# A change to a kernel

A Trainium2 kernel in Tile. Each change is traced through the code before it is run; then its result is given, and at the end why.

## The inputs

From the reference program:

~~~python
kernel_name = 'mk_perceiver_d1_seqx_r4_3a2d67'
~~~

The reference program's inputs, by name, type and shape:

~~~text
x: float32 [64, 64, 256]
ctx_1024: float32 [64, 256, 256]
L0_xattn_Wq: float32 [256, 256]
L0_xattn_bq: float32 [256]
L0_xattn_Wk: float32 [256, 256]
L0_xattn_bk: float32 [256]
L0_xattn_Wv: float32 [256, 256]
L0_xattn_bv: float32 [256]
L0_xattn_Wo: float32 [256, 256]
L0_xattn_bo: float32 [256]
L0_attn_w_qkv: float32 [256, 768]
L0_attn_b_qkv: float32 [768]
L0_attn_w_out: float32 [256, 256]
L0_attn_b_out: float32 [256]
L0_ffn_w_gate: float32 [1024, 256]
L0_ffn_w_up: float32 [1024, 256]
L0_ffn_w_down: float32 [256, 1024]
~~~

## The kernel

This version passes the check below. Lines that stand in the diff are not repeated here, as marked.

~~~python
# ... lines 1 to 3 stand in the diff
from concourse import mybir
from concourse._compat import with_exitstack
F32 = mybir.dt.float32
BF16 = mybir.dt.bfloat16
AF = mybir.ActivationFunctionType
ALU = mybir.AluOpType
AX = mybir.AxisListType
PSUM = bass.MemoryType.PSUM
P = 128
D = 256
H = 16
E = D // H
KC = D // P
NJ = P // (2 * E)
B = 64
# ... lines 19 to 28 stand in the diff
NEG = -3.0e38
EPS = 1e-5
@with_exitstack
def tile_perceiver(ctx: ExitStack, tc: tile.TileContext, a: dict, out: bass.AP):
    nc = tc.nc
    order = ctx.enter_context(ExitStack())
    const = ctx.enter_context(tc.tile_pool(name="const", bufs=1))
    io = ctx.enter_context(tc.tile_pool(name="io", bufs=3))
    act = ctx.enter_context(tc.tile_pool(name="act", bufs=2))
    att = ctx.enter_context(tc.tile_pool(name="att", bufs=2))
    small = ctx.enter_context(tc.tile_pool(name="small", bufs=4))
    ps_sc = ctx.enter_context(tc.tile_pool(name="ps_sc", bufs=1, space=PSUM))
    ps_mm = ctx.enter_context(tc.tile_pool(name="ps_mm", bufs=4, space=PSUM))
    def mm_tile(name, dtype=F32):
        return ps_mm.tile([P, 512 if dtype == F32 else 1024], dtype, tag="mm", name=name)
    def constant(name, dtype=F32, eng=None):
        src = a[name]
        t = const.tile(list(src.shape), dtype, name=name)
# ... lines 47 to 54 stand in the diff
        nc.sync.dma_start(t, a["ctx"][bp])
        return t
    cTs = {0: load_ctx(0)}
    wT = {n: constant("w" + n, eng=nc.sync) for n in "kv"}
    bkc = constant("bk_c")
    xs = {0: load_x(0)}
    ident = constant("ident")
    wT["q"] = constant("wq", eng=nc.sync)
    par = constant("par")
    qpar = constant("qpar")
    bqc, bqkc = constant("bq_c"), constant("bqk_c")
    bqc, bqkc = constant("bq_c"), constant("bqk_c")
    sel = constant("sel", BF16)
    cTs[1] = load_ctx(1)
    wT["o"] = constant("wo", eng=nc.sync)
    causal = constant("causal")
    bvc, bv2c = constant("bv_c"), constant("bv2_c")
    brow = att.tile([P, 2, D], F32, tag="PT", name="brow")
    for i, name in enumerate(("bo_r", "bo2_r")):
        nc.scalar.dma_start(brow[:, i, :], a[name])
    xs[1] = load_x(1)
    wqkv = constant("wqkv", eng=nc.sync)
    wout = constant("wout", eng=nc.sync)
    ident16 = const.tile([P, P], BF16, name="ident16")
# ... lines 79 to 85 stand in the diff
    def query_bias(col, name):
        t = const.tile([P, KC, 2], F32, name=name)
        for hg in range(KC):
            nc.vector.tensor_scalar(t[:, hg, :], qpar, col[:, hg:hg + 1], None, ALU.mult)
        return t
    bqm, bqm2 = query_bias(bqc, "bqm"), query_bias(bqkc, "bqm2")
    def out_bias(w, vcol, brow, name):
        rep = att.tile([P, KC, P], F32, tag="PS", name=f"rep_{name}")
        nc.vector.tensor_copy(rep, vcol.unsqueeze(2).to_broadcast([P, KC, P]))
        pm = mm_tile(f"ob_{name}")
        for kc in range(KC):
            nc.tensor.matmul(pm[:, 0:D], rep[:, kc, :], w[:, kc, :], start=(kc == 0),
                             stop=(kc == KC - 1))
        t = const.tile([P, D], F32, name=name)
        nc.vector.tensor_tensor(t, pm[:, 0:D], brow, ALU.add)
        return t
    msl = []
    for i in range(2):
# ... lines 104 to 157 stand in the diff
        return pm
    def queries(w, bias, xnT, name, qm, hg):
        pm = features(w, hg * P, xnT, f"q_{name}_{hg}")
        for h in range(2):
            nc.scalar.activation(qm[:, hg, :, h, :], pm.rearrange("p (b q) -> p b q", q=T),
                                 AF.Identity, bias=bias[:, hg, h:h + 1], scale=qpar[:, h:h + 1])
    def keys(w, c0, bias, src, name, kT, hg):
        pm = features(w, c0 + hg * P, src, f"k_{name}_{hg}")
# ... lines 166 to 177 stand in the diff
            nc.tensor.matmul(pm[:, 0:D], yT[:, kc, i * P:(i + 1) * P], w[:, kc, :], start=(kc == 0),
# ... lines 179 to 189 stand in the diff
                nc.tensor.matmul(sc[:, j, hg * S:(hg + 1) * S],
                                 qm[r, hg, b, :, :].rearrange("p h q -> p (h q)"),
                                 kT[r, hg, k0:k0 + S], start=True, stop=True)
        nm = small.tile([P, NJ, KC], F32, tag="nm", name=f"nm_{n}")
        nc.vector.tensor_reduce(nm, sc.rearrange("p j (c s) -> p j c s", s=S), AX.X, ALU.max,
                                negate=True)
        ms = msl[n % 2]
        nc.vector.tensor_copy(ms[:, :, 0:KC], nm)
        nc.vector.tensor_tensor(nm, nm, ms[:, :, 0:KC], ALU.subtract)
        nc.vector.tensor_copy(ms[:, :, KC:2 * KC], nm)
        nc.vector.tensor_tensor(ms[:, :, 2 * KC:3 * KC], nm, ms[:, :, KC:2 * KC], ALU.subtract)
        return ms
    def max_rows(n, ms):
        pt = mm_tile(f"mtp_{n}", BF16)
        nc.tensor.transpose(pt[:, 0:P], ms.rearrange("p j s -> p (j s)"), ident16)
        mT = small.tile([P, P], BF16, tag="mT", name=f"mT_{n}", bufs=2)
# ... lines 206 to 212 stand in the diff
                r = slice(2 * E * j, 2 * E * (j + 1))
                nc.tensor.matmul(sc[:, j, hg * S:(hg + 1) * S], sel[r, hg, :],
                                 mT[r, :].unsqueeze(1).to_broadcast([2 * E, SC, P]),
                                 start=True, stop=False, skip_group_check=True)
            for c in range(SC):
                for j in range(NJ):
                    r = slice(2 * E * j, 2 * E * (j + 1))
                    o = hg * S + c * P
                    nc.tensor.matmul(sc[:, j, o:o + P], kT[r, hg, k0 + c * P:k0 + (c + 1) * P],
                                     qm[r, hg, b, :, :].rearrange("p h q -> p (h q)"),
                                     start=False, stop=True, skip_group_check=True)
        pT = att.tile([P, NJ, KC, SC, P], F32, tag="PT", name=f"PT_{n}")
        pS = att.tile([P, NJ, KC, P], F32, tag="PS", name=f"PS_{n}")
        for j in range(0, NJ, 2):
            nc.scalar.activation(pT[:, j:j + 2].rearrange("p j c k n -> p j (c k n)"), sc[:, j:j + 2, :],
                                 AF.Exp)
            nc.gpsimd.tensor_tensor(pS[:, j:j + 2], pT[:, j:j + 2, :, 0, :], pT[:, j:j + 2, :, 1, :],
                                    ALU.add)
        return pT, pS
    def cross_av(n, pT, pS, v, yT):
        av = mm_tile(f"av_{n}")
        for hg in range(KC):
            for c in range(SC):
                for j in range(NJ):
                    d0 = hg * P + 2 * E * j
                    nc.tensor.matmul(av[2 * E * j:2 * E * (j + 1), hg * P:(hg + 1) * P],
                                     v[:, (n % 2) * SC + c, d0:d0 + 2 * E], pT[:, j, hg, c, :],
                                     start=(c == 0), stop=(c == SC - 1))
        for hg in range(KC):
            for j in range(NJ):
                nc.tensor.matmul(av[2 * E * j:2 * E * (j + 1), D + hg * P:D + (hg + 1) * P],
                                 ones[:, 0:2 * E], pS[:, j, hg, :], start=True, stop=True)
        a4 = av.rearrange("p (c h q) -> p c h q", h=2, q=T)
        t = small.tile([P, 2 * KC, T], F32, tag="keep", name=f"keep_{n}", bufs=2)
        nc.scalar.activation(t, a4[:, :, 0, :], AF.Copy, scale=par[:, 0:1])
        leave(1, lambda: cross_out(n, a4, t, yT))
# ... lines 249 to 264 stand in the diff
            d["y"] = ln_rstd(d["mv"], nm)
        def norm():
            d["xn"] = ln_apply(xg, d["mv"], d["y"], nm)
        def turn(kc):
            if not kc:
                d["xnT"] = act.tile([P, KC, NT], F32, tag="xnT", name=f"xnT_{nm}")
            transposed(d["xn"], nm, d["xnT"], kc)
        def query(hg):
            if not hg:
                d["qm"] = act.tile([P, KC, G, 2, T], F32, tag="sqm", name=f"sqm_{g}", bufs=1)
            queries(wqkv, bqm2, d["xnT"], nm, d["qm"], hg)
        def key(hg):
            if not hg:
                d["kT"] = act.tile([P, KC, NT], F32, tag="skT", name=f"skT_{g}", bufs=1)
            keys(wqkv, D, bqkc[:, KC + hg:KC + hg + 1], d["xnT"], nm, d["kT"], hg)
        def value(i0):
            if not i0:
                d["v"] = act.tile([P, NI, D], F32, tag="sv", name=f"sv_{g}", bufs=1)
            values(wqkv, 2 * D, d["xnT"], nm, d["v"], i0)
        def scores(hg, j0):
            scs = [mm_tile(f"ssc_{g}_{hg}_{j0 + i}") for i in range(2)]
            for b in range(G):
                for h in range(2):
                    for i in range(2):
                        r = slice(2 * E * (j0 + i), 2 * E * (j0 + i + 1))
                        nc.tensor.matmul(scs[i][h * T:(h + 1) * T, b * T:(b + 1) * T],
                                         d["qm"][r, hg, b, h, :], d["kT"][r, hg, b * T:(b + 1) * T],
                                         start=True, stop=True)
            for i in range(2):
                leave(0, lambda i=i: masked(hg, j0 + i, scs[i]))
# ... lines 295 to 301 stand in the diff
            nc.gpsimd.tensor_tensor(t, t, mx.unsqueeze(2).to_broadcast([P, G, T]), ALU.subtract)
        def exps(hg, j0):
            for j in (j0, j0 + 1):
                nc.scalar.activation(s[hg, j], s[hg, j], AF.Exp)
        def normalise(hg, j0):
            for j in (j0, j0 + 1):
                leave(1, lambda j=j: divided(hg, j))
        def divided(hg, j):
            t = s[hg, j]
            tot = small.tile([P, G], F32, tag="stot", name=f"stot_{nm}_{hg}_{j}")
            nc.vector.reduce_sum(tot, t, axis=AX.X)
            nc.vector.reciprocal(tot, tot)
            nc.gpsimd.tensor_tensor(t, t, tot.unsqueeze(2).to_broadcast([P, G, T]), ALU.mult)
        def transpose(hg, j0):
            for j in (j0, j0 + 1):
                t = s.pop((hg, j))
                pt = mm_tile(f"stp_{g}_{hg}_{j}")
                for bp in range(G // 2):
                    nc.tensor.transpose(pt[:, bp * P:(bp + 1) * P],
                                        t[:, 2 * bp:2 * bp + 2, :].rearrange("p b k -> p (b k)"),
# ... lines 322 to 328 stand in the diff
            av = [mm_tile(f"sav_{g}_{hg}_{bl}") for bl in range(2)]
            for bp in range(G // 2):
                for bl in range(2):
                    r = slice(bl * T, (bl + 1) * T)
                    for j in range(NJ):
                        d0 = hg * P + 2 * E * j
                        nc.tensor.matmul(av[bl][2 * E * j:2 * E * (j + 1), bp * P:(bp + 1) * P],
# ... lines 336 to 342 stand in the diff
        def keep(hg, bl, a4, t):
            y4 = d["yT"][:, hg, :].rearrange("p (bp bl q) -> p bp bl q", bl=2, q=T)
            nc.vector.scalar_tensor_tensor(y4[:, :, bl, :], a4[:, :, 1, :], par[:, 1:2], t, ALU.mult,
# ... lines 346 to 369 stand in the diff
        nc.vector.tensor_reduce(amax, src, AX.X, ALU.max, apply_absolute_value=True)
        nc.vector.tensor_scalar(amax, amax, EPS, None, ALU.max)
        scale = small.tile([P, k], F32, tag=f"qscale{k}", name=f"qscale_{name}")
        nc.vector.reciprocal(scale, amax)
        nc.vector.tensor_scalar(scale, scale, 127.0, None, ALU.mult)
        unit = small.tile([P, k], F32, tag=f"qunit{k}", name=f"qunit_{name}")
        nc.vector.tensor_scalar(unit, amax, 1.0 / 127.0, None, ALU.mult)
# ... lines 377 to 382 stand in the diff
            d["y"] = ln_rstd(d["mv"], nm)
        def norm():
            d["xn"] = ln_apply(xg, d["mv"], d["y"], nm)
        def row_scales():
            leave(0, scale_rows)
        def scale_rows():
            scale, unit = row_scale(d["xn"], f"x{g}")
            u = d["u"] = small.tile([P, 2, NI], F32, tag="units", name=f"units_{g}", bufs=2)
            nc.vector.tensor_scalar(u[:, 0, :], unit, g_unit, None, ALU.mult)
            nc.vector.tensor_scalar(u[:, 1, :], unit, u_unit, None, ALU.mult)
            for i in range(NI):
                nc.vector.tensor_scalar(d["xn"][:, i, :], d["xn"][:, i, :], scale[:, i:i + 1], MAGIC,
                                        ALU.mult, ALU.add)
        def round_rows():
            d["q"] = act.tile([P, NI, D], BF16, tag="q", name=f"q_{nm}", bufs=1)
            nc.vector.tensor_scalar(d["q"], d["xn"], MAGIC, 127.0, ALU.subtract, ALU.min)
        def turn_rows():
            pt = mm_tile(f"qtp_{nm}", BF16)
            for i in range(NI):
                for kc in range(KC):
# ... lines 403 to 409 stand in the diff
                for kc in range(KC):
                    nc.tensor.matmul(pm, d["qT"][:, i, kc, :], w[:, kc, n0:n0 + 512],
                                     start=(kc == 0), stop=(kc == KC - 1))
            if not n0:
                h[i] = act.tile([P, 1, FF], F32, tag="h", name=f"h_{nm}_{i}")
            sl = act.tile([P, 512], F32, tag="silu", name=f"silu_{nm}_{i}_{n0}")
            nc.scalar.activation(sl, gate, AF.Silu, scale=d["u"][:, 0, i:i + 1])
            leave(1, lambda: nc.vector.scalar_tensor_tensor(
                h[i][:, 0, n0:n0 + 512], up, d["u"][:, 1, i:i + 1], sl, ALU.mult, ALU.mult))
        def scale_hidden(i):
            scs[i], units[i] = row_scale(h[i], f"h{nm}_{i}")
            nc.vector.tensor_tensor(units[i], units[i], d_unit, ALU.mult)
        def scale_up(i):
            nc.scalar.activation(h[i], h[i], AF.Identity, scale=scs[i], bias=magic)
        def subtract(i):
            hq = hqs[i] = act.tile([P, FF], BF16, tag="hq", name=f"hq_{nm}_{i}", bufs=1)
            nc.vector.tensor_scalar(hq, h[i][:, 0, :], MAGIC, 127.0, ALU.subtract, ALU.min)
        def turn_hidden(i):
            pt = mm_tile(f"hqtp_{nm}_{i}", BF16)
            for k in range(FC):
                nc.tensor.transpose(pt[:, k * P:(k + 1) * P], hqs[i][:, k * P:(k + 1) * P], ident16)
            t = hqs[i] = act.tile([P, FC, P], BF16, tag="hqT", name=f"hqT_{nm}_{i}")
            nc.scalar.copy(t.rearrange("p k n -> p (k n)"), pt)
        def down(i):
            pm = mm_tile(f"down_{nm}_{i}")
            for k in range(FC):
                nc.tensor.matmul(pm[:, 0:D], hqs[i][:, k, :], wd[:, k, :], start=(k == 0),
                                 stop=(k == FC - 1))
            leave(0, lambda: nc.vector.scalar_tensor_tensor(
                xg[:, i, :], pm[:, 0:D], units[i], xg[:, i, :], ALU.mult, ALU.add))
        def first_half(i):
            if i >= 3:
                turn_hidden(i - 3)
            if i >= 2 and i - 2 < NI:
                scale_up(i - 2)
                leave(1, lambda: subtract(i - 2))
            if i < NI:
                gate_up(i, 0)
        def second_half(i):
            if i < NI:
                gate_up(i, 512)
            if i >= 3:
                down(i - 3)
# ... lines 453 to 459 stand in the diff
            steps += [(True, 1, lambda i=i: first_half(i)), (True, 1, lambda i=i: second_half(i))]
        return steps + [(False, 1, store)]
    LEFT = 4
    streams = [[], []]
    count = [1, 1]
    ready = [0, 0]
    place = [0]
    later = []
    owner = [None]
    clock = [0]
    def leave(delay, f):
        later.append((clock[0] + delay, owner[0], f))
    def tick():
        clock[0] += 1
        flush()
    def flush(whose=None):
        go = [e for e in later if whose == "all" or e[0] <= clock[0] or (whose is not None and
                                                                        e[1] == whose)]
        later[:] = [e for e in later if e not in go]
        for _, _, f in go:
            f()
    def run(k):
        flush(k)
        owner[0] = k
        _, _, f = streams[k].pop(0)
        f()
# ... lines 486 to 494 stand in the diff
                run(k)
# ... lines 496 to 508 stand in the diff
        streams[k] += steps
        count[k] = len(steps)
    mvs = {}
# ... lines 512 to 529 stand in the diff
            if g:
                add_bias(xs[g], bo_r, 2 * hg)
            yield
    def project(bp, half):
        if half == 0:
            kTs[bp] = att.tile([P, KC, 2 * S], F32, tag="kT", name=f"kT_{bp}")
        if half < 2:
            keys(wT["k"], 0, bkc[:, half:half + 1], cTs[bp], f"a{bp}", kTs[bp], half)
        if half == 2:
            vs[bp] = att.tile([P, 2 * SC, D], F32, tag="v", name=f"v_{bp}")
        if half >= 2:
            values(wT["v"], 0, cTs[bp], f"a{bp}", vs[bp], 2 * (half - 2))
        if half == 3 and bp + 2 < B // 2:
            cTs[bp + 2] = load_ctx(bp + 2)
    order.enter_context(tc.manual_schedule(engines={
        mybir.EngineType.PE, mybir.EngineType.Activation, mybir.EngineType.DVE,
        mybir.EngineType.Pool}))
    first = prepare(0)
    for _ in range(3):
        next(first)
        flush()
    for half in range(4):
        project(0, half)
    for _ in first:
# ... lines 554 to 610 stand in the diff
    while streams[0]:
        fill()
        flush()
    begin(1, ffn(NG - 1, xs[NG - 1]))
    finish(1)
    order.close()
def _layouts(inputs):
    import ml_dtypes
    import numpy as np
    def f(name):
        return np.asarray(inputs[name], dtype=np.float32)
    def tiles(w):
        return w.reshape(w.shape[0] // P, P, w.shape[1]).transpose(1, 0, 2)
    def column(v):
        return v.reshape(-1, P).T
    def row(v):
        return np.broadcast_to(v, (P, v.shape[0]))
    bqkv = f("L0_attn_b_qkv")
    first = (np.arange(P) // E) % 2 == 0
    par = np.stack([first, ~first], 1).astype(np.float32)
    slot = np.arange(P) % 32
# ... lines 632 to 638 stand in the diff
        "qpar": par * E ** -0.5,
        "sel": np.broadcast_to(sel[:, :, None], (P, KC, P)).astype(ml_dtypes.bfloat16),
        "causal": np.where(np.arange(T)[None, :] <= q[:, None], 0.0, NEG).astype(np.float32),
        "bq_c": column(f("L0_xattn_bq")), "bk_c": column(f("L0_xattn_bk")),
        "bv_c": column(f("L0_xattn_bv")), "bo_r": row(f("L0_xattn_bo")),
        "bqk_c": column(bqkv[:2 * D]), "bv2_c": column(bqkv[2 * D:]),
        "bo2_r": row(f("L0_attn_b_out")),
        "wqkv": tiles(f("L0_attn_w_qkv")), "wout": tiles(f("L0_attn_w_out")),
        "wgate": tiles(f("L0_ffn_w_gate").T), "wup": tiles(f("L0_ffn_w_up").T),
        "wdown": tiles(f("L0_ffn_w_down").T),
    }
    for n in "qkvo":
        r["w" + n] = tiles(f("L0_xattn_W" + n).T)
    return {k: np.ascontiguousarray(v) for k, v in r.items()}
def kernel(**inputs):
    import concourse.bacc as _bacc
    import concourse.tile as _tile
    from concourse import mybir as _mybir
    from concourse.bass_utils import run_bass_kernel_spmd as _run
    nc = _bacc.Bacc("TRN2", target_bir_lowering=False, num_devices=1)
    arrays, args = {}, {}
    for name, arr in _layouts(inputs).items():
# ... lines 661 to 669 stand in the diff
~~~

## The check

Each version is built for the chip and then run in the instruction-level simulator with its race detector on. The run must end, and the outputs must be finite and agree with the reference within bounds. A version can fail by a data race, a semaphore race, a deadlock, NaN or inf, wrong values, a read of memory that it has not written, or a refusal by the build. The simulator fills memory that was never written with NaN and refuses most reads of bytes that still belong to an earlier tile. Tile gives a tile its slot at its first write; tiles of one tag take their slots in the order in which the code first writes them, while other ready work may be reordered; a deadlock over slots is found when the kernel is built.

## Change 1, to the kernel above

~~~diff
--- before.py
+++ after.py
@@ -1,3 +1,4 @@
+import itertools
 from contextlib import ExitStack
 import concourse.bass as bass
 import concourse.tile as tile
@@ -19,10 +20,11 @@
 T = 64
 S = 256
 SC = S // P
-G = 8
-NG = B // G
-NT = G * T
-NI = NT // P
+GB = (4, 4, 8, 8, 8, 8, 8, 6, 6, 4)
+NG = len(GB)
+FIRST = [sum(GB[:g]) for g in range(NG)]
+GROUP = [g for g in range(NG) for _ in range(GB[g])]
+MT = max(GB) * T // P
 FF = 1024
 FC = FF // P
 MAGIC = 12582912.0
@@ -47,8 +49,9 @@
         (eng or nc.scalar).dma_start(t, src)
         return t
     def load_x(g):
-        t = io.tile([P, NI, D], F32, tag="x", name=f"x_{g}", bufs=4)
-        nc.sync.dma_start(t, a["x"][g])
+        i0, ni = FIRST[g] * T // P, GB[g] * T // P
+        t = io.tile([P, ni, D], F32, tag="x", name=f"x_{g}", bufs=5)
+        nc.sync.dma_start(t, a["x"][:, i0:i0 + ni, :])
         return t
     def load_ctx(bp):
         t = io.tile([P, KC, 2 * S], F32, tag="cT", name=f"cT_{bp}", bufs=2)
@@ -79,7 +82,7 @@
     nc.vector.tensor_copy(ident16, ident)
     magic = const.tile([P, 1], F32, name="magic")
     nc.gpsimd.memset(magic, MAGIC)
-    mhalf = const.tile([P, NI], F32, name="mhalf")
+    mhalf = const.tile([P, MT], F32, name="mhalf")
     nc.gpsimd.memset(mhalf, -0.5)
     ones = const.tile([P, P], F32, name="ones")
     nc.gpsimd.memset(ones, 1.0)
@@ -104,54 +107,66 @@
         t = const.tile([P, NJ, 32], BF16, name=f"msl_{i}")
         nc.gpsimd.memset(t, 0.0)
         msl.append(t)
-    def load_quantised(name, ni, no, eng):
-        raw = att.tile([P, ni, no], F32, tag="PT", name=f"wffn_{name}")
-        eng.dma_start(raw, a["w" + name])
-        flat = raw.rearrange("p c d -> p (c d)")
-        part = small.tile([P, 1], F32, tag="wpart", name=f"wpart_{name}")
-        nc.vector.tensor_reduce(part, flat, AX.X, ALU.add, apply_absolute_value=True)
+    weights = {}
+    def quantised(name, ni, no):
+        t = const.tile([P, ni, no], BF16, name=f"wq_{name}")
+        unit = const.tile([P, 1], F32, name=f"unit_{name}")
+        weights[name] = t, unit
+        k = ni // 2
+        raw = [act.tile([P, FF], F32, tag="h", name=f"wffn_{name}_{i}") for i in range(2)]
+        for i in range(2):
+            nc.sync.dma_start(raw[i].rearrange("p (c d) -> p c d", d=no),
+                              a["w" + name][:, i * k:(i + 1) * k, :])
+        yield
+        part = small.tile([P, 2], F32, tag="wpart", name=f"wpart_{name}")
+        for i in range(2):
+            nc.vector.tensor_reduce(part[:, i:i + 1], raw[i], AX.X, ALU.add,
+                                    apply_absolute_value=True)
+        yield
         total = mm_tile(f"wtotal_{name}")
-        nc.tensor.matmul(total[:, 0:1], ones, part, start=True, stop=True)
-        unit = const.tile([P, 1], F32, name=f"unit_{name}")
+        for i in range(2):
+            nc.tensor.matmul(total[:, 0:1], ones, part[:, i:i + 1], start=(i == 0), stop=(i == 1))
         nc.vector.tensor_scalar(unit, total[:, 0:1], 1.0 / (P * ni * no), EPS, ALU.mult, ALU.max)
         scale = small.tile([P, 1], F32, tag="wscale", name=f"wscale_{name}")
         nc.vector.reciprocal(scale, unit)
-        nc.vector.tensor_scalar(flat, flat, scale, MAGIC, ALU.mult, ALU.add)
-        nc.vector.tensor_scalar(flat, flat, MAGIC + 1.0, MAGIC - 1.0, ALU.min, ALU.max)
-        t = const.tile([P, ni, no], BF16, name=f"wq_{name}")
-        nc.gpsimd.tensor_scalar(t.rearrange("p c d -> p (c d)"), flat, MAGIC, None, ALU.subtract)
-        return t, unit
+        for i in range(2):
+            yield
+            nc.vector.tensor_scalar(raw[i], raw[i], scale, MAGIC, ALU.mult, ALU.add)
+            nc.vector.tensor_scalar(raw[i], raw[i], MAGIC + 1.0, MAGIC - 1.0, ALU.min, ALU.max)
+            nc.gpsimd.tensor_scalar(t[:, i * k:(i + 1) * k, :].rearrange("p c d -> p (c d)"), raw[i],
+                                    MAGIC, None, ALU.subtract)
+        yield
     def ln_stats(src, name, mv, tiles):
         for i in tiles:
             st = small.tile([P, 6], F32, tag="st", name=f"st_{name}_{i}")
             nc.vector.bn_stats(st, src[:, i, :])
             nc.vector.bn_aggr(mv[:, i, :], st)
     def ln_rstd(mv, name):
-        var = small.tile([P, NI], F32, tag="var", name=f"var_{name}")
+        var = small.tile([P, mv.shape[1]], F32, tag="var", name=f"var_{name}")
         nc.gpsimd.tensor_scalar(var, mv[:, :, 1], EPS, None, ALU.add)
-        y = small.tile([P, NI], F32, tag="rstd", name=f"rstd_{name}")
-        nc.gpsimd.tensor_tensor(y, var, mhalf, ALU.pow)
-        t = small.tile([P, NI], F32, tag="newton", name=f"newton_{name}")
+        y = small.tile([P, mv.shape[1]], F32, tag="rstd", name=f"rstd_{name}")
+        nc.gpsimd.tensor_tensor(y, var, mhalf[:, 0:mv.shape[1]], ALU.pow)
+        t = small.tile([P, mv.shape[1]], F32, tag="newton", name=f"newton_{name}")
         nc.gpsimd.tensor_tensor(t, y, y, ALU.mult)
         nc.gpsimd.tensor_tensor(t, t, var, ALU.mult)
         nc.gpsimd.tensor_scalar(t, t, -0.5, 1.5, ALU.mult, ALU.add)
         nc.gpsimd.tensor_tensor(y, y, t, ALU.mult)
         return y
     def ln_apply(src, mv, y, name):
-        xn = act.tile([P, NI, D], F32, tag="xn", name=f"xn_{name}", bufs=2)
-        for i in range(NI):
+        xn = act.tile(list(src.shape), F32, tag="xn", name=f"xn_{name}", bufs=2)
+        for i in range(src.shape[1]):
             nc.vector.tensor_scalar(xn[:, i, :], src[:, i, :], mv[:, i, 0:1], y[:, i:i + 1],
                                     ALU.subtract, ALU.mult)
         return xn
-    def moments(name):
-        return small.tile([P, NI, 2], F32, tag="mv", name=f"mv_{name}")
+    def moments(name, ni):
+        return small.tile([P, ni, 2], F32, tag="mv", name=f"mv_{name}")
     def transposed(src, name, t, kc):
         pt = mm_tile(f"tp_{name}_{kc}")
-        for i in range(NI):
+        for i in range(src.shape[1]):
             nc.tensor.transpose(pt[:, i * P:(i + 1) * P], src[:, i, kc * P:(kc + 1) * P], ident)
-        nc.scalar.copy(t[:, kc, :], pt)
+        nc.scalar.copy(t[:, kc, :], pt[:, 0:t.shape[2]])
     def features(w, c0, src, name):
-        pm = mm_tile(name)
+        pm = mm_tile(name)[:, 0:src.shape[2]]
         for kc in range(KC):
             nc.tensor.matmul(pm, w[:, kc, c0:c0 + P], src[:, kc, :], start=(kc == 0),
                              stop=(kc == KC - 1))
@@ -166,12 +181,13 @@
         nc.scalar.activation(kT[:, hg, :], pm, AF.Identity, bias=bias)
     def values(w, c0, src, name, v, i0):
         pm = mm_tile(f"v_{name}_{i0}")
-        for i in range(2):
+        k = min(2, v.shape[1] - i0)
+        for i in range(k):
             for kc in range(KC):
                 nc.tensor.matmul(pm[:, i * D:(i + 1) * D],
                                  src[:, kc, (i0 + i) * P:(i0 + i + 1) * P],
                                  w[:, kc, c0:c0 + D], start=(kc == 0), stop=(kc == KC - 1))
-        nc.scalar.copy(v[:, i0:i0 + 2, :], pm.rearrange("p (i d) -> p i d", d=D))
+        nc.scalar.copy(v[:, i0:i0 + k, :], pm[:, 0:k * D].rearrange("p (i d) -> p i d", d=D))
     def add_projected(w, yT, xg, name, i):
         pm = mm_tile(f"o_{name}_{i}")
         for kc in range(KC):
@@ -179,11 +195,13 @@
                              stop=(kc == KC - 1))
         leave(0, lambda: nc.vector.tensor_tensor(xg[:, i, :], pm[:, 0:D], xg[:, i, :], ALU.add))
     def add_bias(xg, bias, i0):
-        nc.gpsimd.tensor_tensor(xg[:, i0:i0 + 2, :], xg[:, i0:i0 + 2, :],
-                                bias.unsqueeze(1).to_broadcast([P, 2, D]), ALU.add)
+        k = min(2, xg.shape[1] - i0)
+        if k > 0:
+            nc.gpsimd.tensor_tensor(xg[:, i0:i0 + k, :], xg[:, i0:i0 + k, :],
+                                    bias.unsqueeze(1).to_broadcast([P, k, D]), ALU.add)
     def scores_max(n, qm, kT):
         sc = ps_sc.tile([P, NJ, 512], F32, tag="sc", name=f"sc_{n}")
-        b, k0 = n % G, (n % 2) * S
+        b, k0 = n - FIRST[GROUP[n]], (n % 2) * S
         for hg in range(KC):
             for j in range(NJ):
                 r = slice(2 * E * j, 2 * E * (j + 1))
@@ -206,7 +224,7 @@
         nc.scalar.copy(mT, pt[:, 0:P])
         return mT
     def probabilities(n, qm, kT, mT):
-        b, k0 = n % G, (n % 2) * S
+        b, k0 = n - FIRST[GROUP[n]], (n % 2) * S
         sc = ps_sc.tile([P, NJ, 512], F32, tag="sc", name=f"scT_{n}")
         for hg in range(KC):
             for j in range(NJ):
@@ -249,16 +267,18 @@
     def cross_out(n, a4, t, yT):
         nc.vector.scalar_tensor_tensor(t, a4[:, :, 1, :], par[:, 1:2], t, ALU.mult, ALU.add)
         nc.vector.reciprocal(t[:, KC:, :], t[:, KC:, :])
-        b = n % G
+        b = n - FIRST[GROUP[n]]
         nc.vector.tensor_tensor(yT[:, :, b * T:(b + 1) * T], t[:, 0:KC, :], t[:, KC:, :], ALU.mult)
     def later_stats(src, name, mv, tiles):
         leave(0, lambda: ln_stats(src, name, mv, tiles))
     def self_attention(g, xg, yTa):
         nm = f"s{g}"
+        G, NI = GB[g], xg.shape[1]
+        NT = NI * P
         d, s, pTs = {}, {}, {}
         def add_cross(i):
             if not i:
-                d["mv"] = moments(nm)
+                d["mv"] = moments(nm, NI)
             add_projected(wT["o"], yTa, xg, f"a{g}", i)
             later_stats(xg, nm, d["mv"], (i,))
         def root():
@@ -295,7 +315,7 @@
         def masked(hg, j, sc):
             k = f"{nm}_{hg}_{j}"
             t = s[hg, j] = att.tile([P, G, T], F32, tag="s", name=f"s_{k}", bufs=4)
-            nc.vector.tensor_tensor(t, sc.rearrange("p (b k) -> p b k", k=T),
+            nc.vector.tensor_tensor(t, sc[:, 0:NT].rearrange("p (b k) -> p b k", k=T),
                                     causal.unsqueeze(1).to_broadcast([P, G, T]), ALU.add)
             mx = small.tile([P, G], F32, tag="smax", name=f"smax_{k}")
             nc.vector.tensor_reduce(mx, t, AX.X, ALU.max)
@@ -322,7 +342,7 @@
                                         ident)
                 pT = pTs[hg, j] = att.tile([P, G // 2, P], F32, tag="spT", name=f"spT_{g}_{hg}_{j}",
                                            bufs=4)
-                nc.scalar.copy(pT.rearrange("p b n -> p (b n)"), pt)
+                nc.scalar.copy(pT.rearrange("p b n -> p (b n)"), pt[:, 0:NT])
         def product(hg):
             if not hg:
                 d["yT"] = act.tile([P, KC, NT], F32, tag="yT", name=f"yT_{nm}", bufs=3)
@@ -336,7 +356,7 @@
                                          d["v"][r, bp, d0:d0 + 2 * E], pTs[hg, j][r, bp, :], start=True,
                                          stop=True)
             for bl in range(2):
-                a4 = av[bl].rearrange("p (bp h q) -> p bp h q", h=2, q=T)
+                a4 = av[bl][:, 0:NT].rearrange("p (bp h q) -> p bp h q", h=2, q=T)
                 t = small.tile([P, G // 2, T], F32, tag="skeep", name=f"skeep_{g}_{hg}_{bl}", bufs=2)
                 nc.scalar.activation(t, a4[:, :, 0, :], AF.Copy, scale=par[:, 0:1])
                 leave(1, lambda bl=bl, a4=a4, t=t: keep(hg, bl, a4, t))
@@ -346,24 +366,26 @@
                                            ALU.add)
         def add_self(i):
             if not i:
-                mvs[g] = moments(f"f{g}")
+                mvs[g] = moments(f"f{g}", NI)
             add_projected(wout, d["yT"], xg, nm, i)
             later_stats(xg, f"f{g}", mvs[g], (i,))
         def step(pe, lag, *calls):
             return pe, lag, lambda: [f(*k) for f, *k in calls]
         return [
-            *(step(True, 1, (add_cross, i)) for i in range(NI)), step(False, 1, (root,)),
-            step(False, 2, (norm,)), step(True, 1, (turn, 0)), step(True, 1, (turn, 1)),
+            *(step(True, min(i, 0), (add_cross, i)) for i in range(NI)), step(False, 1, (root,)),
+            step(False, 2, (norm,)), step(True, 1, (turn, 0)), step(True, 0, (turn, 1)),
             step(True, 1, (query, 0)),
-            step(True, 1, (key, 0)), step(True, 1, (query, 1)), step(True, 1, (key, 1)),
-            step(True, 1, (scores, 0, 0)), step(True, 1, (value, 0)), step(True, 1, (scores, 0, 2)),
-            step(True, 1, (value, 2), (exps, 0, 0)), step(False, 1, (normalise, 0, 0), (exps, 0, 2)),
-            step(True, 3, (transpose, 0, 0), (normalise, 0, 2)), step(True, 1, (scores, 1, 0)),
-            step(True, 2, (transpose, 0, 2)), step(True, 1, (scores, 1, 2)),
+            step(True, 0, (key, 0)), step(True, 0, (query, 1)), step(True, 0, (key, 1)),
+            step(True, 1, (scores, 0, 0)), step(True, 0, (value, 0)), step(True, 0, (scores, 0, 2)),
+            *([step(True, 1, (value, 2), (exps, 0, 0))] if NI > 2 else
+              [step(False, 1, (exps, 0, 0))]),
+            step(False, 1, (normalise, 0, 0), (exps, 0, 2)),
+            step(True, 3, (transpose, 0, 0), (normalise, 0, 2)), step(True, 0, (scores, 1, 0)),
+            step(True, 2, (transpose, 0, 2)), step(True, 0, (scores, 1, 2)),
             step(True, 1, (product, 0), (exps, 1, 0)), step(False, 1, (normalise, 1, 0), (exps, 1, 2)),
             step(True, 3, (transpose, 1, 0), (normalise, 1, 2)), step(False, 1, (add_bias, xg, bo2_r, 0)),
             step(True, 2, (transpose, 1, 2)), step(True, 1, (product, 1), (add_bias, xg, bo2_r, 2)),
-            *(step(True, 1, (add_self, i)) for i in range(NI))]
+            *(step(True, not i, (add_self, i)) for i in range(NI))]
     def row_scale(src, name):
         k = src.shape[1]
         amax = small.tile([P, k], F32, tag=f"amax{k}", name=f"amax_{name}")
@@ -377,6 +399,8 @@
         return scale, unit
     def ffn(g, xg):
         nm = f"f{g}"
+        NI = xg.shape[1]
+        (wg, g_unit), (wu, u_unit), (wd, d_unit) = (weights[k] for k in ("gate", "up", "down"))
         d, h, hqs, units, scs = {}, {}, {}, {}, {}
         def root():
             d["mv"] = mvs.pop(g)
@@ -403,7 +427,7 @@
                     o = (i * KC + kc) * P
                     nc.tensor.transpose(pt[:, o:o + P], d["q"][:, i, kc * P:(kc + 1) * P], ident16)
             qT = d["qT"] = act.tile([P, NI, KC, P], BF16, tag="qT", name=f"qT_{nm}", bufs=1)
-            nc.scalar.copy(qT.rearrange("p i k n -> p (i k n)"), pt)
+            nc.scalar.copy(qT.rearrange("p i k n -> p (i k n)"), pt[:, 0:NI * KC * P])
         def gate_up(i, n0):
             gate, up = mm_tile(f"gate_{nm}_{i}_{n0}"), mm_tile(f"up_{nm}_{i}_{n0}")
             for w, pm in ((wg, gate), (wu, up)):
@@ -453,7 +477,7 @@
             if 0 < i <= NI:
                 leave(0, lambda: scale_hidden(i - 1))
         def store():
-            nc.gpsimd.dma_start(out[g], xg)
+            nc.gpsimd.dma_start(out[:, FIRST[g] * T // P:FIRST[g] * T // P + NI, :], xg)
         steps = [(False, 1, root), (False, 2, norm), (False, 1, row_scales), (False, 2, round_rows),
                  (True, 1, turn_rows)]
         for i in range(NI + 3):
@@ -486,9 +510,13 @@
         owner[0] = None
         if streams[k]:
             ready[k] = place[0] + streams[k][0][1]
-    def fill():
+    def fill(to_come=0):
         place[0] += 1
         tick()
+        steps = sum(e[0] for k in range(2) for e in streams[k][:len(streams[k]) - LEFT * k])
+        for _ in range(-(-steps // to_come) if to_come else 1):
+            one_step()
+    def one_step():
         able = [k for k in range(2) if len(streams[k]) > LEFT * k and ready[k] <= place[0]]
         for k in list(able):
             if not streams[k][0][0]:
@@ -496,13 +524,14 @@
                 if not streams[k] or ready[k] > place[0] or not streams[k][0][0]:
                     able.remove(k)
         if able:
-            run(max(able, key=lambda k: (not k and len(streams[0]) > count[0] - NI,
+            run(max(able, key=lambda k: (not k and len(streams[0]) > count[0] - heads[0],
                                          len(streams[k]) / count[k] - 0.25 * k)))
     def finish(k):
         flush("all")
         while streams[k]:
             run(k)
             flush("all")
+    heads = [0]
     def begin(k, steps):
         if not streams[k]:
             ready[k] = place[0]
@@ -512,18 +541,19 @@
     qms, kTs, vs, yTs = {}, {}, {}, {}
     def prepare(g):
         nm = f"a{g}"
-        mv = moments(nm)
+        G, NI = GB[g], xs[g].shape[1]
+        mv = moments(nm, NI)
         ln_stats(xs[g], nm, mv, range(NI))
         yield
         y = ln_rstd(mv, nm)
         yield
         xn = ln_apply(xs[g], mv, y, nm)
         yield
-        xnT = act.tile([P, KC, NT], F32, tag="xnT", name=f"xnT_{nm}")
+        xnT = act.tile([P, KC, G * T], F32, tag="xnT", name=f"xnT_{nm}")
         for kc in range(KC):
             transposed(xn, nm, xnT, kc)
         qms[g] = act.tile([P, KC, G, 2, T], F32, tag="qm", name=f"qm_{g}")
-        yTs[g] = act.tile([P, KC, NT], F32, tag="yT", name=f"yT_a{g}", bufs=3)
+        yTs[g] = act.tile([P, KC, G * T], F32, tag="yT", name=f"yT_a{g}", bufs=3)
         yield
         for hg in range(KC):
             queries(wT["q"], bqm, xnT, nm, qms[g], hg)
@@ -554,57 +584,58 @@
         pass
     ms = scores_max(0, qms[0], kTs[0])
     bo_r = out_bias(wT["o"], bvc, brow[:, 0, :], "bo_r1")
-    ahead = iter(())
+    bo2_r = out_bias(wout, bv2c, brow[:, 1, :], "bo_r2")
+    add_bias(xs[0], bo_r, 0)
+    xs[2], xs[3] = load_x(2), load_x(3)
+    ternary = itertools.chain(quantised("gate", KC, FF), quantised("up", KC, FF),
+                              quantised("down", FC, D))
+    ahead = prepare(1)
     for n in range(B):
-        g, b, bp = n // G, n % G, n // 2
+        g, bp = GROUP[n], n // 2
+        G, b = GB[g], n - FIRST[g]
+        left = 5 * (G - b)
         mT = max_rows(n, ms)
         flush()
         if b == 0 and g:
             finish(0)
             begin(0, self_attention(g - 1, xs[g - 1], yTs[g - 1]))
+            heads[0] = xs[g - 1].shape[1]
             if g > 1:
                 begin(1, ffn(g - 2, xs[g - 2]))
-        fill()
-        if b == 2:
+        fill(left)
+        if G == 4 and b or b == max(0, G // 2 - 2):
             next(ahead, None)
         flush()
         pT, pS = probabilities(n, qms[g], kTs[bp], mT)
-        fill()
+        next(ternary, None)
+        fill(left - 1)
         flush()
         tick()
         if bp + 1 < B // 2:
             project(bp + 1, 2 * (n % 2))
-        fill()
+        fill(left - 2)
         flush()
         if n + 1 < B:
-            ms = scores_max(n + 1, qms[(n + 1) // G], kTs[(n + 1) // 2])
+            ms = scores_max(n + 1, qms[GROUP[n + 1]], kTs[(n + 1) // 2])
         tick()
         cross_av(n, pT, pS, vs[bp], yTs[g])
         tick()
-        next(ahead, None)
-        fill()
+        if b >= G // 2 - 2:
+            next(ahead, None)
+        fill(left - 3)
         tick()
         if bp + 1 < B // 2:
             project(bp + 1, 2 * (n % 2) + 1)
-        fill()
-        if b == 1 and g + 1 < NG:
-            if g > 2:
-                while len(streams[1]) > count[1]:
-                    run(1)
-            if g:
-                xs[g + 1] = load_x(g + 1)
-            ahead = prepare(g + 1)
-        if n == 0:
-            bo2_r = out_bias(wout, bv2c, brow[:, 1, :], "bo_r2")
-        elif n == 1:
-            for i0 in range(0, NI, 2):
-                add_bias(xs[0], bo_r, i0)
-        elif n == 2:
-            wg, g_unit = load_quantised("gate", KC, FF, nc.sync)
-        elif n == 4:
-            wu, u_unit = load_quantised("up", KC, FF, nc.sync)
-        elif n == 6:
-            wd, d_unit = load_quantised("down", FC, D, nc.sync)
+        fill(left - 4)
+        next(ternary, None)
+        if b == 1 and 2 <= g < NG - 2:
+            while len(streams[1]) > count[1]:
+                run(1)
+            xs[g + 2] = load_x(g + 2)
+        if b == G - 1 and g + 2 < NG:
+            for _ in ahead:
+                pass
+            ahead = prepare(g + 2)
     finish(0)
     begin(0, self_attention(NG - 1, xs[NG - 1], yTs[NG - 1]))
     begin(1, ffn(NG - 2, xs[NG - 2]))
@@ -632,7 +663,7 @@
     sel = np.stack([(slot < 3 * KC) & (slot % KC == hg) for hg in range(KC)], 1)
     q = np.arange(P) % T
     r = {
-        "x": f("x").reshape(NG, NI, P, D).transpose(0, 2, 1, 3),
+        "x": f("x").reshape(-1, P, D).transpose(1, 0, 2),
         "ctx": f("ctx_1024").reshape(B // 2, 2 * S, KC, P).transpose(0, 3, 2, 1),
         "ident": np.eye(P, dtype=np.float32),
         "par": par,
@@ -661,9 +692,9 @@
         arrays[f"in_{name}_dram"] = arr
         args[name] = nc.dram_tensor(f"in_{name}_dram", arr.shape, _mybir.dt.from_np(arr.dtype),
                                     kind="ExternalInput").ap()
-    out = nc.dram_tensor("out_0_dram", (NG, P, NI, D), F32, kind="ExternalOutput").ap()
+    out = nc.dram_tensor("out_0_dram", (P, B * T // P, D), F32, kind="ExternalOutput").ap()
     with _tile.TileContext(nc) as tc:
         tile_perceiver(tc, args, out)
     r = _run(nc, [arrays], core_ids=[0])
-    got = r.results[0]["out_0_dram"].reshape(NG, P, NI, D)
-    return got.transpose(0, 2, 1, 3).reshape(B, T, D)
+    got = r.results[0]["out_0_dram"].reshape(P, B * T // P, D)
+    return got.transpose(1, 0, 2).reshape(B, T, D)
~~~

### Trace

1. Hunks in order.
- Imports `itertools`.
- Replaces `G=8` by `GB = (4, 4, 8, 8, 8, 8, 8, 6, 6, 4)`, with `FIRST`, `GROUP` and `MT`.
- `load_x`: tag `x`, 5 slots, `ni` tiles from a relaid DRAM array.
- `mhalf` gets width `MT`.
- `load_quantised` becomes the generator `quantised`, with raw weights in tag `h`.
- `ln_*`, `moments`, `transposed`, `features`, `values` and `add_bias` take sizes from shapes.
- `scores_max`, `probabilities` and `cross_out` index by `n - FIRST[GROUP[n]]`.
- `self_attention` and `ffn` get local sizes and sliced PSUM reads, and `self_attention` new lags.
- `fill(to_come)` may run several steps; `heads` is added.
- `prepare` allocates by `G * T`.
- Main loop: earlier `out_bias`, loads and `prepare`; new conditions for `next(ahead)`.
- Output is `(P, B * T // P, D)`.

2. Shapes. The sum 4+4+40+12+4 is 64. `FIRST` is 0, 4, 8, 16, 24, 32, 40, 48, 54, 60. All starts are even, and `n % 2` and `n // 2`, taken from the global `n`, still pair contexts correctly. Tile counts are 2, 4, 3 or 2, and `MT` is 4. Each load starts at `FIRST[g]/2`: 0, 2, 4, 8, ..., 24, 27, 30, and the last ends at 32, which matches `B * T // P`.

3. Three-tile groups. Does `values` overrun at `i0 = 2`? `k = min(2, 3 - 2)` is 1, and both the matmuls and the copy use `k`. For two tiles, `step(True, 1, (value, 2), ...)` is left out and `add_bias(..., 2)` gets `k = 0`. `turn_rows` copies only `pt[:, 0:NI * KC * P]`, the columns its transposes wrote. The masked scores read `sc[:, 0:NT]`, and `G` blocks of 64 were written. These close.

4. Slots of `x`. `xs[0]` to `xs[3]` come before or at loop start, and `xs[4]` at g=2 is the fifth. At g=3, `xs[5]` needs the slot of `xs[0]`. Group 2 started `ffn(0)`, group 3 appends `ffn(1)`, and `while len(streams[1]) > count[1]: run(1)` drains `ffn(0)` with its `store` before the load is written. The same holds up to `xs[9]` at g=7. No slot cycle follows.

5. Ternary weights. Each `quantised` has five yields: after the loads, after the sums, two in the last loop, and one at the end. Fifteen `next` calls at two per `n` finish at the first call of n=7. `ffn(0)` begins at n=8 and reads `weights[k]` there, so all three pairs exist and are written. The raw tiles occupy both slots of `h`; their last reads precede the next `quantised` loads, and the first `h[i]` comes later. That closes.

6. `bo2_r` and `brow`. `brow` holds one slot of `PT`, and both `out_bias` calls now precede the loop, so the reads of `brow` end before the second `pT` needs that slot. The two `rep` tiles take both `PS` slots, and each is read by its own matmuls before the first `pS` needs one.

7. PSUM `mm`, four slots, with several steps per `fill`. `product` leaves two `av` tiles to `keep`, and `gate_up` leaves `up` for the deferred multiply, which makes three. A second step of the same stream first runs `flush(k)`, which traces that stream's pending readers. `max_rows` after the last `fill` can then take the fourth slot. No cycle was found here.

8. Is `qms[g + 1]` ready when the last `n` of group g calls `scores_max(n + 1, qms[GROUP[n + 1]], ...)`? `prepare` yields after `ln_stats` (1), `ln_rstd` (2), `ln_apply` (3), the transposes with the tile creation (4), then once for each `hg` of `for hg in range(KC)` (5 and 6). So `queries(..., hg=1)` is traced only by the sixth `next`. In group g the iterator is `prepare(g + 1)`, made at the end of group g-1, after every `next` of that iteration.

9. Count for G=4. `G == 4 and b or b == max(0, G // 2 - 2)` holds for b = 0, 1, 2, 3, and `b >= G // 2 - 2` always holds. Before `scores_max` of b=3 there are 4 + 3 = 7 calls, at least 6. Good.

10. Count for G=8. The first condition holds at b=2 only: 1. The second holds at b = 2, 3, 4, 5, 6 before the `scores_max` of b=7: 5. The total is 6, exactly enough.

11. Count for G=6. `max(0, 6 // 2 - 2)` is 1, so the first condition holds at b=1 only: 1. The second holds at b = 1, 2, 3, 4 before the `scores_max` of b=5: 4. The total is 5. The second call of b=5 stands after `cross_av`, which is after `scores_max`, and `for _ in ahead: pass` is later still.

12. Follow group 7, n = 48 to 53. At n=53, `scores_max(54, qms[8], kTs[27])` runs. `GROUP[54]` is 8, so `b` is 0. After five calls `qms[8]` exists, so there is no missing dictionary key, and its `hg = 0` half has been written by `queries`. The loop `for hg in range(KC)` then reads `qm[r, 1, 0, :, :]`, a region of this tile with no writer so far in program order. The sixth call, after `cross_av(53, ...)`, writes it.

13. Could another line write it first? `fill`, `tick` and `flush` run only the two streams and `later`, and none of these advances `ahead`. `queries` traces its activations directly with no `leave`. PE and ACT are both under `manual_schedule`, and the later write can be ordered only after the earlier-traced read. So nothing closes the gap.

14. What bytes are there? Tag `qm` in pool `act` has two slots. `qms[8]` is the ninth tile and reuses a slot of an earlier `qms`, most likely `qms[6]` with shape `[P, 2, 8, 2, 64]`, 8192 bytes per partition. The new tile has 6144 bytes, and its `hg = 1` half lies at bytes 3072 to 6143, inside what the old tile wrote. The read therefore meets an earlier tile's bytes, which the simulator refuses. Without that refusal the row maxima would come from stale queries.

15. The same happens in group 8 at n=59, where `scores_max(60, qms[9], ...)` again has only five calls before it. Group 9 has no follower.

16. Remaining places. `ahead` after group 7 becomes `prepare(9)`, and `xs[9]` was loaded at n=49. Group 8 creates no successor, since `g + 2 < NG` fails. The final reshape `(P, 32, D)` transposed matches the input layout.

17. Weighing. Layouts, slots and weights close. The deciding fault is the fixed number of `next(ahead)` calls in a six-batch group, one short of the six pieces of `prepare`. It occurs in the traced program order on every schedule: a matmul reads half of `qms[8]` before any write. The forecast is a read of memory the tile has not written, still holding an earlier tile's data; wrong values would be the lesser alternative.

Verdict before the run: it reads memory that it has not written, or goes out of bounds (chance of passing: 4 in 100).

### Result

The version read memory that it had not written, or went out of bounds.

~~~text
RuntimeError: Attempt to read data for sbuf tensor qm_8_9450 (id: 1064) accessed memory that's potentially conflicting with
  - qm_6_6465 (line 555, id: 743)
~~~

## Trying a fix

Steps 8 to 15 of the trace found this fault. The message's `qm_8` is `qms[8]`, whose second half is unwritten when n=53 reads it; `qm_6`, id 743, is the earlier tile whose bytes remain. The repair must finish `ahead` before `scores_max` crosses a group boundary, n=59 included.

~~~diff
--- before.py
+++ after.py
@@ -617,4 +617,7 @@
         flush()
         if n + 1 < B:
+            if b == G - 1:
+                for _ in ahead:
+                    pass
             ms = scores_max(n + 1, qms[GROUP[n + 1]], kTs[(n + 1) // 2])
         tick()
~~~

In groups of six the sixth piece of `prepare` now precedes the read in `scores_max`; groups of four and eight have already traced all six pieces, so there the loop only ends the generator. The risk is the `mm` slots: up to two `av` tiles and one `up` may await deferred readers, and the added `features` tile is the fourth, read at once by ACT. A hidden fault in the last, smaller groups remains possible, but their sizes and slices appear consistent. Chance of passing: 88 in 100.

The patched version passed the check.

The patched version passed the check; it was not run on a chip. The patch cures the fault at both boundaries, n=53 and n=59, because the whole of `prepare` is traced before the read. It gives up the late place of the sixth piece, which now stands ahead of `scores_max` and `cross_av` in the PE and ACT order. The condition `if b >= G // 2 - 2:` could instead start one batch earlier for groups of six, which by count gives the sixth call before the read. The later `for _ in ahead:` now finds nothing to do. In groups of four the seventh `next` has already ended the generator, so the added loop does nothing there; only in groups of eight does it just end it.

## Why change 1 failed

The rule comes from the code: all six pieces of `prepare` must be traced before the next group's first `scores_max`, since that call reads both `hg` halves.

Before the change every group had eight batches. The iterator made at the end of b=1 got one call at b=2 and five after `cross_av` at b = 2 to 6, exactly six before the read.

A chip would read the earlier group's queries too. Those give only the row maxima, a shift that cancels when each row is divided by its sum unless `AF.Exp` overflows or underflows, so harm to the output is not settled (not run).

The trace in hindsight. The forecast was right. Step 11 decided it by counting five `next` calls against the six pieces listed in step 8, and steps 12 to 14 followed the read to the stale half. Step 17's "a matmul reads half of `qms[8]`" is loose: as step 12 has it, only batch 0 of the `hg` = 1 half is read. The second place, in step 15 at n=59 with `qms[9]`, is real by the same count, and the patched version closes it with the same lines. The pass also bears out, in the simulator, the slot and PSUM conclusions of steps 4 to 7 for the patched order.

To carry over. When a generator is advanced a fixed number of times per group and group sizes become variable, count the `next` calls before the first consumer for every size, and compare with the number of pieces up to the last write that consumer reads.
